# A change to a kernel

A Trainium2 kernel in raw Bass. Each change is traced through the code before it is run; then its result is given, and at the end why.

## The inputs

From the reference program:

~~~python
kernel_name = 'mk_cond_seq_d2_seqx_r2_331cf4'
~~~

The reference program's inputs, by name, type and shape:

~~~text
x: float32 [4, 1024, 512]
cond_1024: float32 [4, 512]
L0_cond_ln_g: float32 [512]
L0_cond_ln_b: float32 [512]
L0_cond_Wg: float32 [512, 512]
L0_cond_bg: float32 [512]
L0_cond_Wb: float32 [512, 512]
L0_cond_bb: float32 [512]
L0_cond_Wqkv: float32 [1536, 512]
L0_cond_bqkv: float32 [1536]
L0_cond_Wp: float32 [512, 512]
L0_cond_bp: float32 [512]
L0_cond_W1: float32 [2048, 512]
L0_cond_b1: float32 [2048]
L0_cond_W2: float32 [512, 2048]
L0_cond_b2: float32 [512]
L1_cond_g1: float32 [512]
L1_cond_w_ada1: float32 [1024, 512]
L1_cond_b_ada1: float32 [1024]
L1_cond_w_qkv: float32 [1536, 512]
L1_cond_b_qkv: float32 [1536]
L1_cond_w_proj: float32 [512, 512]
L1_cond_b_proj: float32 [512]
L1_cond_g2: float32 [512]
L1_cond_w_ada2: float32 [1024, 512]
L1_cond_b_ada2: float32 [1024]
L1_cond_w_fc1: float32 [2048, 512]
L1_cond_b_fc1: float32 [2048]
L1_cond_w_fc2: float32 [512, 2048]
L1_cond_b_fc2: float32 [512]
~~~

## The kernel

This version passes the check below. Parts that the changes do not touch are left out, as marked.

~~~python
from contextlib import ExitStack
from itertools import islice
import concourse.bass as bass
from concourse import mybir
FP32, BF16, F32R = mybir.dt.float32, mybir.dt.bfloat16, mybir.dt.float32r
ALU = mybir.AluOpType
ACT = mybir.ActivationFunctionType
AX = mybir.AxisListType
P = 128
B, T, D = 4, 1024, 512
H, HD = 16, 32
FF = 2048
TT = T // P
KC = D // P
FC = FF // P
HALF = 512
NJ = 4
NQ = H // NJ
STEPS = 8
CHUNKS = 16
RING = [t % 3 for t in range(60)] + [0, 1, 2, 1]
BACK = [next(d for d in range(1, 64) if RING[(t - d) % 64] == RING[t]) for t in range(64)]
LN_EPS, RMS_EPS, Q_EPS = 1e-5, 1e-6, 1e-5
MAGIC = 12582912.0
# ... lines 25 to 31 stand in the diff
    def mark(self, ins):
        self.n += 1
        return ins.then_inc(self.sem, 1)
    def wait(self):
        self.eng.wait_ge(self.sem, self.start + self.n)
    def wait_alone(self):
        self.wait()
        self.eng.sem_inc(self.sem, 1)
        self.n += 1
    def close(self):
        assert self.n == self.total, f"{self.n} instructions are marked, {self.total} stated"
class Semaphores:
    def __init__(self, nc):
        self.nc, self.all = nc, []
    def new(self, name):
        self.all.append(self.nc.alloc_semaphore(name))
        return self.all[-1]
    def clear(self):
        self.nc.clear_and_free_semaphores(self.all)
        self.nc.all_engine_barrier()
def identity(pool, tile, sem):
    pool.memset(tile, 0.0).then_inc(sem, 1)
    pool.wait_ge(sem, 1)
    pool.affine_select(out=tile, in_=tile, compare_op=ALU.not_equal, fill=1.0, base=0,
# ... lines 56 to 234 stand in the diff
    EXP_CREDIT = max(BACK)
    MX_CREDIT = max(BACK)
    ROUNDS = 3
    PV_CREDIT = 4 * ROUNDS
    SET = NJ + 1 + 1 + ROUNDS + 1
# ... lines 240 to 243 left out
        sb = lambda n, s, d: ctx.enter_context(nc.sbuf_tensor(name + n, s, d))
        sem = lambda n: sems.new(name + n)
        self.nc, self.scale, self.out_scale, self.ident = nc, scale, out_scale, ident
        self.qh, self.ql, self.kh, self.kl = stage
        self.staged, self.values, self.tok = staged, values, tok
# ... lines 249 to 256 left out
        self.sum = sb("sum", [P, self.NS, HALF], FP32)
        self.ones = sb("unit", [P, HD], FP32)
        self.ots = sb("ots", [P, 2, HALF], FP32)
# ... lines 260 to 274 left out
        self.s_pv = sem("pv")
# ... lines 276 to 284 left out
        ch = Chain(pool, self.s_set)
# ... lines 286 to 326 left out
        for dst, at, src in ((self.q, 0, self.qh), (self.q, 1, self.qh), (self.q, 2, self.ql),
                             (self.k, 0, self.kh), (self.k, 1, self.kl), (self.k, 2, self.kh)):
# ... lines 329 to 355 left out
    def sums(self, pool, k, N, u):
        for r in range(self.ROUNDS):
            n = 2 * self.ROUNDS * N + self.ROUNDS * u + r
            tile = self.sum[:, (2 * self.ROUNDS * k + self.ROUNDS * u + r) % self.NS, :]
            kt = 3 * r
            pool.wait_ge(self.s_exp, CHUNKS * N + TT * u + kt + 1 + 1 + self.EXP_CREDIT)
            pool.wait_ge(self.s_pv, n - self.NS + 1 + self.PV_CREDIT)
            pair = pool.tensor_tensor(tile, self.key_tile(u, kt), self.key_tile(u, kt + 1), ALU.add)
            if kt + 2 < TT:
                pair.then_inc(self.s_part, 1)
                pool.wait_ge(self.s_part, 2 * (2 * N + u) + r + 1)
                pool.wait_ge(self.s_exp, CHUNKS * N + TT * u + kt + 2 + 1 + self.EXP_CREDIT)
                pool.tensor_tensor(tile, tile, self.key_tile(u, kt + 2), ALU.add).then_inc(self.s_sum, 1)
            else:
                pair.then_inc(self.s_sum, 1)
# ... lines 371 to 383 left out
        at = CHUNKS * j + c
# ... lines 385 to 394 left out
        at = CHUNKS * j + n
# ... lines 396 to 405 left out
        at = 2 * self.ROUNDS * k + self.ROUNDS * u + r
# ... lines 407 to 490 left out
        with self.nc.allow_low_precision(reason="what fp32r leaves of an fp32 value fits fp32r"):
# ... lines 492 to 519 left out
def layer0(nc, ins, mod, x_in, x_out, ss1, ident, ps):
    ctx, sems = ExitStack(), Semaphores(nc)
    with ctx:
        sb = lambda n, s, d: ctx.enter_context(nc.sbuf_tensor("a_" + n, s, d))
        sem = lambda n: sems.new("a_" + n)
# ... lines 525 to 531 stand in the diff
        tok = hT[:, :].rearrange("p (t d) -> p t d", t=TT)
        stage = [sb(n, [P, KC, T], F32R) for n in ("qh", "ql", "kh", "kl")]
        late = [t[:, :, :].bitcast(FP32).rearrange("p k t -> p (k t)") for t in stage]
        wp = late[0][:, 0:KC * D].rearrange("p (k n) -> p k n", k=KC)
        mod_r = late[0][:, KC * D:(KC + 2) * D].rearrange("p (i d) -> p i d", i=2)
        bp = late[0][:, (KC + 2) * D:(KC + 3) * D]
# ... lines 538 to 549 stand in the diff
        s_var, s_sd = sem("var"), sem("sd_ok")
        s_z = sem("z")
        s_tr, s_trA, s_trD = sem("tr"), sem("trA"), sem("trD")
        s_qk, s_hi, s_lo = sem("qk"), sem("hi"), sem("lo")
        s_vp, s_val = sem("vp"), sem("val")
# ... lines 555 to 590 stand in the diff
                                     mod[bass.ds(b, 1), :, :].rearrange("a i d -> a (i d)").broadcast_to([P, 2 * D])).then_inc(s_late, 16)
# ... lines 592 to 597 stand in the diff
                sp.sem_inc(s_store, 16)
                batches(sp, first, batch)
# ... lines 600 to 607 stand in the diff
                    for t in range(TT):
# ... lines 609 to 626 stand in the diff
                    att.credits_pe(pe)
                def batch(b, last):
                    for v in range(2 * UN + TT):
                        if v < 2:
                            pe.wait_ge(s_trA, KC * b + KC // 2 * (v + 1))
                            pe.wait_ge(s_trD, KC * b + KC // 2 * (v + 1))
# ... lines 633 to 637 left out
                        for k in range(KC):
                            if v < 2 * UN:
                                m, c = UNITS[v]
                                lhs, rhs = w[:, k, m * P:(m + 1) * P], hT_f[:, k, c * HALF:(c + 1) * HALF]
# ... lines 642 to 644 left out
                            mm = pe.matmul(ps[:, bank(v), :], lhs, rhs, start=k == 0, stop=k == KC - 1)
# ... lines 646 to 652 stand in the diff
                    pe.wait_ge(att.s_o, 2 * H * (b + 1) + 2)
                    for n, (c, k) in enumerate(HALVES):
                        for i in range(4):
                            mm = pe.transpose(ps[:, n, i * P:(i + 1) * P], tok[:, 4 * c + i, k * P:(k + 1) * P], ident)
                        mm.then_inc(s_op, 1)
# ... lines 658 to 660 left out
                    for t in range(TT):
                        for k in range(KC):
                            mm = pe.matmul(ps[:, t, :], oT[:, k, t * P:(t + 1) * P], wp[:, k, :],
                                           start=k == 0, stop=k == KC - 1)
                        mm.then_inc(s_y, 1)
                    if not last:
                        front(b + 1, b)
                batches(pe, first, batch)
            @block.scalar
            def _(act):
                def roots(b):
# ... lines 672 to 683 stand in the diff
                    act.wait_ge(s_w, 16 * 3)
                    att.credits_act(act)
                def batch(b, last):
                    for v, (m, c) in enumerate(UNITS):
# ... lines 688 to 690 left out
                            act.wait_ge(s_ss, TT * b + 1)
# ... lines 692 to 698 stand in the diff
                            act.wait_ge(s_op, UN * b + n + 1)
                            act.activation(oT[:, k, c * HALF:(c + 1) * HALF], ps[:, n, :], ACT.Copy).then_inc(s_opA, 1)
                    if not last:
                        roots(b + 1)
                    for t in range(TT):
                        act.wait_ge(s_var1, TT * b + t + 1)
                        act.activation(sd[1][:, t:t + 1], mv[1][:, t, 1:2], ACT.Sqrt, bias=LN_EPS).then_inc(s_sd1, 1)
# ... lines 706 to 714 left out
            def _(dve):
# ... lines 716 to 725 left out
                def normalize(ch, b):
                    dve.wait_ge(s_sd, b + 1)
                    dve.wait_ge(s_var, b + 1)
                    ch.mark(dve.reciprocal(rs[0][:, :], sd[0][:, :]))
                    ch.wait()
                    for t in range(TT):
                        dve.tensor_scalar(xn[:, t, :], xn[:, t, :], mv[0][:, t, 0:1], rs[0][:, t:t + 1],
# ... lines 733 to 747 stand in the diff
                        stats(ch, t)
# ... lines 749 to 751 left out
                    dve.wait_ge(s_w, 16 * 3)
                def batch(b, last):
                    for v in range(2 * UN + TT):
                        if v < 2 * UN:
# ... lines 756 to 759 left out
                            dve.scalar_tensor_tensor(lo[:, m % KC, cols], ps[:, bank(v), :], bqk[:, m:m + 1],
                                                     hi[:, m % KC, cols], ALU.add, ALU.subtract).then_inc(s_lo, 1)
                        else:
                            t = v - 2 * UN
                            dve.wait_ge(s_ss, TT * b + 1)
                            dve.wait_ge(s_vp, TT * b + t + 1)
# ... lines 766 to 771 stand in the diff
                            dve.wait_ge(s_res, 16 * (b + 1))
                            dve.wait_ge(s_late, 48 * (b + 1))
                            if not last:
                                dve.wait_ge(s_x, 16 * (b + 2))
                        if i < TT:
                            dve.tensor_tensor(h1[:, i, :], h1[:, i, :], bp, ALU.add).then_inc(s_xb, 1)
# ... lines 778 to 789 left out
                    for t in range(TT + 2):
# ... lines 791 to 807 left out
                        if 1 <= t <= TT:
                            dve.wait_ge(s_var1, TT * b + t)
                            dve.tensor_scalar(xv[:, t - 1, :], h1[:, t - 1, :], mv[1][:, t - 1, 0:1], rs[1][:, t - 1:t],
                                              ALU.subtract, ALU.mult).then_inc(s_zt, 1)
                        if t >= 2:
                            dve.wait_ge(s_hb, TT * b + t - 1)
                            dve.tensor_tensor(h1[:, t - 2, :], h1[:, t - 2, :], xv[:, t - 2, :], ALU.add).then_inc(s_x1, 1)
# ... lines 815 to 820 stand in the diff
    ctx, sems = ExitStack(), Semaphores(nc)
    with ctx:
        sb = lambda n, s, d: ctx.enter_context(nc.sbuf_tensor("b_" + n, s, d))
        sem = lambda n: sems.new("b_" + n)
# ... lines 825 to 828 left out
        ones = sb("ones", [P, P], FP32)
# ... lines 830 to 840 left out
        late = [t[:, :, :].bitcast(FP32).rearrange("p k t -> p (k t)") for t in stage]
# ... lines 842 to 847 left out
        s_w, s_mod, s_late, s_one = sem("w_in"), sem("mod_in"), sem("late_in"), sem("one")
# ... lines 849 to 852 left out
        s_rnd = [sem(f"rnd{i}") for i in range(2)]
# ... lines 854 to 857 left out
        KINDS = {"X": (KC, sem("xt"), sem("xtc")),
                 "R": (2, sem("dr"), sem("drc")),
                 "QK": (UN, sem("qk"), sem("qf")),
                 "V": (TT, sem("vp"), sem("val")),
                 "T": (KC, sem("tt"), sem("ttc")),
                 "Y": (TT, sem("y"), sem("x2"))}
        s_val, s_x2, s_qf = KINDS["V"][2], KINDS["Y"][2], KINDS["QK"][2]
        att = Attention(nc, ctx, sems, "b_", float(HD) ** -0.5, 1.0, ident, stage, (s_hi, s_lo), xv, tok, ps)
# ... lines 866 to 883 left out
        MT = 10
# ... lines 885 to 924 left out
            def _(pool):
                def attend(b, last):
                    pool.wait_ge(s_val, TT * (b + 1))
                    att.run_pool(pool, b)
                def work(order, nxt, tail):
                    if tail is not None:
                        pool.wait_ge(s_late, 16 * (tail + 1))
                        pool.wait_ge(s_res, 16 * (tail + 1))
                        for t in range(TT):
                            pool.tensor_tensor(xv[:, t, :], xv[:, t, :], bp, ALU.add).then_inc(s_xb, 1)
                    if nxt is not None:
                        for v in range(OWN, UN):
                            pool.wait_ge(s_whole, (UN - OWN) * nxt + v - OWN + 1)
                            hi, lo = parts(v)
                            pool.tensor_tensor(lo, qf[:, v % 4, :], hi.bitcast(FP32), ALU.subtract).then_inc(s_lo, 1)
                att.setup_pool(pool)
                pool.memset(ones[:, :], 1.0).then_inc(s_one, 1)
                pool.sem_inc(s_xb, 1)
                pool.wait_ge(s_w, 16 * 4)
                rounds(pool, attend, work)
# ... lines 945 to 1162 left out
    ctx, sems = ExitStack(), Semaphores(nc)
    with ctx:
        sb = lambda n, s, d: ctx.enter_context(nc.sbuf_tensor("c_" + n, s, d))
        sem = lambda n: sems.new("c_" + n)
# ... lines 1167 to 1186 left out
        s_w1, s_w2, s_b, s_mod = sem("w1_in"), sem("w2_in"), sem("b_in"), sem("mod_in")
        s_x = [sem(f"xin{b}") for b in range(B)]
        s_ms, s_sd, s_rs = sem("ms_ok"), sem("sd"), sem("rs_ok")
        s_v = [sem(f"v_chain{i}") for i in range(2)]
        s_xn, s_xs, s_xb = sem("xn"), sem("xs"), sem("xb_ok")
        s_sc, s_rnd, s_q = ([sem(f"{a}{i}") for i in range(2)] for a in ("sc", "rnd", "q"))
# ... lines 1193 to 1195 left out
        def steps(eng, stages, before_loop=lambda: None):
# ... lines 1197 to 1210 left out
            def _(sp):
                for b in range(B):
                    sp.dma_start(x[:, TT * b:TT * (b + 1), :],
                                 x_in[b * T:(b + 1) * T, :].rearrange("(t p) d -> p t d", p=P)).then_inc(s_x[b], 16)
                    if b == 0:
                        sp.dma_start(mod_r[:, :, :, :].rearrange("p b i d -> p (b i d)"),
                                     rows(mod.rearrange("b i d -> (b i d)"), P)).then_inc(s_mod, 16)
                        sp.dma_start(w1[:, :, :], wq["fc1"]).then_inc(s_w1, 16)
                        for dst, n in ((b2, "b_fc2"), (b1, "b_fc1")):
                            sp.dma_start(dst[:, :], rows(ins[n], P)).then_inc(s_b, 16)
                        sp.dma_start(w2[:, :, :], wq["fc2"]).then_inc(s_w2, 16)
                def store(n, r):
                    sp.wait_ge(s_o, n + 1 + 1)
                    sp.dma_start(out[bass.ds(n * P, P), :], x[:, bass.ds(n, 1), :].rearrange("p a d -> p (a d)")).then_inc(s_st, 16)
                with sp.Fori(0, N) as n:
                    store(n, 0)
                sp.wait_ge(s_st, 16 * N)
# ... lines 1228 to 1230 left out
            def _(pool):
                pool.wait_ge(s_mod, 16)
                pool.wait_ge(s_b, 32)
                def shift(n, r):
                    pool.wait_ge(s_xn, n + 1)
                    pool.tensor_tensor(tk[:, r, :], tk[:, r, :], mt(n, 1), ALU.add).then_inc(s_xs, 1)
                def bias(n, r):
                    pool.tensor_tensor(xt(n), xt(n), b2[:, :], ALU.add).then_inc(s_xb, 1)
                steps(pool, ((4, shift), (4, bias)))
# ... lines 1240 to 1308 left out
                def done(i, n, k):
                    dve.wait_ge(s_v[i], CH * n + k)
# ... lines 1311 to 1363 left out
def build(nc, ins, x_in, x_out):
    ctx = ExitStack()
    with ctx:
        dram = lambda n, s, d: nc.dram_tensor(n, s, d).ap()
        mods = [dram(f"mod{i}", [B, 2, D], FP32) for i in range(3)]
        wq = {n: dram(f"wq_{n}", [P, k, c], BF16) for n, k, c in TERNARY}
        x1, x2 = dram("x1", [B * T, D], FP32), dram("x2", [B * T, D], FP32)
        ident = ctx.enter_context(nc.sbuf_tensor("ident", [P, P], FP32))
        identb = ctx.enter_context(nc.sbuf_tensor("identb", [P, P], BF16))
        dws = ctx.enter_context(nc.sbuf_tensor("dws", [P, len(TERNARY)], FP32))
        ss1 = ctx.enter_context(nc.sbuf_tensor("ss1", [P, B * TT], FP32))
        ss2 = ctx.enter_context(nc.sbuf_tensor("ss2", [P, B * TT], FP32))
        s_id = ctx.enter_context(nc.semaphore("ident_ok"))
        with nc.Block() as block:
            @block.gpsimd
            def _(pool):
                identity(pool, ident[:, :], s_id)
            @block.vector
            def _(dve):
                dve.wait_ge(s_id, 2)
                dve.tensor_copy(identb[:, :], ident[:, :]).then_inc(s_id, 1)
                dve.wait_ge(s_id, 3)
        prepare(nc, ins, mods, wq, dws)
        ps = ctx.enter_context(nc.psum_tensor("ps", [P, 8, HALF], FP32))
# ... lines 1388 to 1410 left out
    ins = {n: nc.dram_tensor("in_" + n, v.shape, mybir.dt.from_np(v.dtype), kind="ExternalInput").ap()
           for n, v in arrays.items()}
# ... lines 1413 to 1416 left out
~~~

## The check

Each version is built for the chip and then run in the instruction-level simulator with its race detector on. The run must end, and the outputs must be finite and agree with the reference within bounds. A version can fail by a data race, a semaphore race, a deadlock, NaN or inf, wrong values, a read of memory that it has not written, or a refusal by the build. The simulator fills memory that was never written with NaN and refuses most reads of bytes that still belong to an earlier tile.

## Change 1, to the kernel above

~~~diff
--- before.py
+++ after.py
@@ -25,7 +25,12 @@
 TERNARY = [("ada1", KC, 2 * D), ("ada2", KC, 2 * D), ("qkv", KC, 3 * D), ("proj", KC, D),
            ("fc1", KC, FF), ("fc2", FC, D)]
 W_AT = {name: i for i, (name, _, _) in enumerate(TERNARY)}
-PIECES = [(i, a, max(1, 2048 // n), n) for i, (_, k, n) in enumerate(TERNARY) for a in range(0, k, max(1, 2048 // n))]
+STREAMS = [("ada1", "ada2"), ("qkv", "proj"), ("fc1",), ("fc2",)]
+PIECES = [[(W_AT[name], a, max(1, 2048 // n), n) for name in names for _, k, n in [TERNARY[W_AT[name]]]
+           for a in range(0, k, max(1, 2048 // n))] for names in STREAMS]
+VECTORS = [("ln_g", KC), ("ln_b", KC), ("bg", KC), ("bb", KC), ("g1", KC), ("g2", KC), ("b_ada1", 2 * KC), ("b_ada2", 2 * KC)]
+ROW = {name: sum(n for _, n in VECTORS[:i]) for i, (name, _) in enumerate(VECTORS)}
+ROWS = sum(n for _, n in VECTORS)
 class Chain:
     def __init__(self, eng, sem, start=0, total=None):
         self.eng, self.sem, self.start, self.total, self.n = eng, sem, start, total, 0
@@ -56,179 +61,10 @@
                        pattern=[[-1, tile.shape[-1]]], channel_multiplier=1).then_inc(sem, 1)
 def rows(ap, n):
     return ap.rearrange("(a n) -> a n", a=1).broadcast_to([n, ap.shape[0]])
+class Pending:
+    mods = wq = dws = None
 def prepare(nc, ins, mods, wq, dws):
-    ctx, sems = ExitStack(), Semaphores(nc)
-    with ctx:
-        sb = lambda n, s, d: ctx.enter_context(nc.sbuf_tensor(n, s, d))
-        sem = lambda n: sems.new(n)
-        cT = sb("p_cT", [P, KC, B], FP32)
-        c4 = sb("p_c4", [B, D], FP32)
-        cq = sb("p_cq", [B, D], FP32)
-        cqT = sb("p_cqT", [P, KC, B], BF16)
-        cs = sb("p_cs", [B, 8], FP32)
-        wgb = sb("p_wgb", [P, 2, KC, D], FP32)
-        vec = sb("p_vec", [B, 6, D], FP32)
-        bada = sb("p_bada", [B, 2, 2 * D], FP32)
-        mod = sb("p_mod", [B, 3, 2, D], FP32)
-        gam = sb("p_gam", [B, D], FP32)
-        ident4 = sb("p_ident", [B, B], FP32)
-        ones = sb("p_ones", [P, P], FP32)
-        wf = [sb(f"p_wf{g}", [P, k, n], FP32) for g, (_, _, k, n) in enumerate(PIECES)]
-        NT = 4
-        wt = [sb(f"p_wt{g}", [P, 2048], BF16) for g in range(NT)]
-        junk = sb("p_junk", [P, 2048], BF16)
-        part = sb("p_part", [P, len(PIECES)], FP32)
-        inv = sb("p_inv", [P, len(TERNARY)], FP32)
-        ps = ctx.enter_context(nc.psum_tensor("p_ps", [P, 8, HALF], FP32))
-        s_small, s_wgb = sem("p_small"), sem("p_wgb_in")
-        s_win = [sem(f"p_win{g}") for g in range(len(PIECES))]
-        s_wout = [sem(f"p_wout{g}") for g in range(NT)]
-        s_id, s_one = sem("p_id"), sem("p_one")
-        s_gb, s_sumA, s_sumD, s_tot, s_inv = (sem(n) for n in ("p_gb", "p_sumA", "p_sumD", "p_tot", "p_inv_ok"))
-        s_rnd, s_tern, s_cT, s_cqT = sem("p_rnd"), sem("p_tern"), sem("p_cTps"), sem("p_cqT_ok")
-        s_emb, s_v, s_cq, s_mout, s_mod = sem("p_emb"), sem("p_v"), sem("p_cq_ok"), sem("p_mout"), sem("p_mod_ok")
-        of = [[g for g, piece in enumerate(PIECES) if piece[0] == i] for i in range(len(TERNARY))]
-        total = lambda i: ps[:, 1 if i % 2 else 3, i:i + 1]
-        flat = lambda g: wf[g][:, :, :].rearrange("p k n -> p (k n)")
-        tern = lambda g: wt[g % NT][:, 0:PIECES[g][2] * PIECES[g][3]]
-        with nc.Block() as block:
-            @block.sync
-            def _(sp):
-                small = [(cT[:, :, :], ins["cT"].rearrange("(k p) b -> p k b", p=P)), (c4[:, :], ins["c"])]
-                small += [(vec[:, i, :], rows(ins[n], B)) for i, n in
-                          enumerate(("ln_g", "ln_b", "bg", "bb", "g1", "g2"))]
-                small += [(bada[:, i, :], rows(ins[n], B)) for i, n in enumerate(("b_ada1", "b_ada2"))]
-                for dst, src in small:
-                    sp.dma_start(dst, src).then_inc(s_small, 16)
-                for i, n in enumerate(("wgT", "wbT")):
-                    sp.dma_start(wgb[:, i, :, :], ins[n].rearrange("(k p) n -> p k n", p=P)).then_inc(s_wgb, 16)
-                for g, (i, a, k, n) in enumerate(PIECES):
-                    sp.dma_start(wf[g][:, :, :], ins["w_" + TERNARY[i][0]][a * P:(a + k) * P, :]
-                                 .rearrange("(k p) n -> p k n", p=P)).then_inc(s_win[g], 16)
-                for i in range(3):
-                    sp.wait_ge(s_mod, i + 1)
-                    sp.dma_start(mods[i], mod[:, i, :, :]).then_inc(s_mout, 16)
-                sp.wait_ge(s_mout, 3 * 16)
-            @block.gpsimd
-            def _(pool):
-                identity(pool, ident4[:, :], s_id)
-                pool.memset(ones[:, :], 1.0).then_inc(s_one, 1)
-                for g, (i, a, k, n) in enumerate(PIECES):
-                    pool.wait_ge(s_tern, g + 1)
-                    pool.dma_start(wq[TERNARY[i][0]][:, a:a + k, :].rearrange("p k n -> p (k n)"), tern(g)).then_inc(s_wout[g % NT], 16)
-                for g in range(NT):
-                    pool.wait_ge(s_wout[g], 16 * len(range(g, len(PIECES), NT)))
-            @block.tensor
-            def _(pe):
-                pe.wait_ge(s_small, 16 * 10)
-                pe.wait_ge(s_wgb, 32)
-                for i in range(2):
-                    for k in range(KC):
-                        mm = pe.matmul(ps[0:B, i, :], cT[:, k, :], wgb[:, i, k, :], start=k == 0, stop=k == KC - 1)
-                mm.then_inc(s_gb, 1)
-                pe.wait_ge(s_id, 2)
-                pe.wait_ge(s_cq, 1)
-                for k in range(KC):
-                    mm = pe.transpose(ps[:, 2, k * B:(k + 1) * B], cq[:, k * P:(k + 1) * P], ident4[:, :])
-                mm.then_inc(s_cT, 1)
-                pe.wait_ge(s_one, 1)
-                for i in range(len(TERNARY)):
-                    if i == 1:
-                        pe.wait_ge(s_mod, 1)
-                    elif i > 1:
-                        pe.wait_ge(s_inv, i - 1)
-                    for g in of[i]:
-                        pe.wait_ge(s_sumA if g % 2 else s_sumD, g // 2 + 1)
-                        mm = pe.matmul(total(i), ones[:, :], part[:, g:g + 1], start=g == of[i][0], stop=g == of[i][-1])
-                    mm.then_inc(s_tot, 1)
-                    if 1 <= i <= 2:
-                        pe.wait_ge(s_cqT, 1)
-                        for j in range(2):
-                            for g in of[i - 1]:
-                                pe.wait_ge(s_tern, g + 1)
-                                _, a, k, n = PIECES[g]
-                                for m in range(k):
-                                    mm = pe.matmul(ps[0:B, 2 + 2 * i + j, :], cqT[:, a + m, :],
-                                                   tern(g)[:, m * n + j * D:m * n + (j + 1) * D],
-                                                   start=a + m == 0, stop=a + m == KC - 1)
-                        mm.then_inc(s_emb, 1)
-            @block.scalar
-            def _(act):
-                for i in range(len(TERNARY) + 1):
-                    for g in of[i] if i < len(TERNARY) else []:
-                        if g % 2:
-                            act.wait_ge(s_win[g], 16)
-                            if g > 1:
-                                act.wait_ge(s_sumA, g // 2)
-                            act.activation(junk[:, 0:PIECES[g][2] * PIECES[g][3]], flat(g), ACT.Abs,
-                                           accum_out=part[:, g:g + 1]).then_inc(s_sumA, 1)
-                    if i:
-                        act.wait_ge(s_inv, i)
-                        for g in of[i - 1]:
-                            act.activation(flat(g), flat(g), ACT.Identity, bias=MAGIC, scale=inv[:, i - 1:i]).then_inc(s_rnd, 1)
-            @block.vector
-            def _(dve):
-                ch = Chain(dve, s_v)
-                dve.wait_ge(s_small, 16 * 10)
-                ch.mark(dve.tensor_reduce(cs[:, 0:1], c4[:, :], AX.X, ALU.max, apply_absolute_value=True))
-                ch.wait()
-                ch.mark(dve.tensor_scalar(cs[:, 1:2], cs[:, 0:1], Q_EPS, None, ALU.max))
-                ch.wait()
-                ch.mark(dve.reciprocal(cs[:, 2:3], cs[:, 1:2]))
-                ch.mark(dve.tensor_scalar(cs[:, 4:5], cs[:, 1:2], 1.0 / 127.0, None, ALU.mult))
-                ch.wait()
-                ch.mark(dve.tensor_scalar(cs[:, 3:4], cs[:, 2:3], 127.0, None, ALU.mult))
-                ch.wait()
-                ch.mark(dve.tensor_scalar(cq[:, :], c4[:, :], cs[:, 3:4], MAGIC, ALU.mult, ALU.add))
-                ch.wait()
-                dve.tensor_scalar(cq[:, :], cq[:, :], MAGIC, None, ALU.subtract).then_inc(s_cq, 1)
-                dve.wait_ge(s_gb, 1)
-                ch.mark(dve.tensor_tensor(gam[:, :], ps[0:B, 0, :], vec[:, 2, :], ALU.add))
-                ch.mark(dve.tensor_tensor(mod[:, 0, 1, :], ps[0:B, 1, :], vec[:, 3, :], ALU.add))
-                ch.wait()
-                ch.mark(dve.tensor_tensor(mod[:, 0, 0, :], gam[:, :], vec[:, 0, :], ALU.mult))
-                ch.wait()
-                ch.mark(dve.tensor_tensor(gam[:, :], gam[:, :], vec[:, 1, :], ALU.mult))
-                ch.wait()
-                dve.tensor_tensor(mod[:, 0, 1, :], mod[:, 0, 1, :], gam[:, :], ALU.add).then_inc(s_mod, 1)
-                dve.wait_ge(s_cT, 1)
-                dve.tensor_copy(cqT[:, :, :], ps[:, 2, 0:KC * B].rearrange("p (k b) -> p k b", k=KC)).then_inc(s_cqT, 1)
-                def sums(i):
-                    for g in of[i]:
-                        dve.wait_ge(s_win[g], 16)
-                        if g % 2 == 0:
-                            dve.tensor_reduce(part[:, g:g + 1], flat(g), AX.X, ALU.add, apply_absolute_value=True).then_inc(s_sumD, 1)
-                    dve.wait_ge(s_tot, i + 1)
-                    ch.mark(dve.tensor_scalar(dws[:, i:i + 1], total(i), 1.0 / (TERNARY[i][1] * P * TERNARY[i][2]),
-                                              Q_EPS, ALU.mult, ALU.max))
-                    ch.wait()
-                    dve.reciprocal(inv[:, i:i + 1], dws[:, i:i + 1]).then_inc(s_inv, 1)
-                def ternary(i):
-                    for g in of[i]:
-                        dve.wait_ge(s_rnd, g + 1)
-                        if g >= NT:
-                            dve.wait_ge(s_wout[g % NT], 16 * (g // NT))
-                            if g < 2 * NT:
-                                dve.wait_ge(s_emb, PIECES[g - NT][0] + 1)
-                        ch.mark(dve.tensor_scalar(tern(g), flat(g), MAGIC, 1.0, ALU.subtract, ALU.min))
-                        ch.wait()
-                        dve.tensor_scalar(tern(g), tern(g), -1.0, None, ALU.max).then_inc(s_tern, 1)
-                def emb(i):
-                    dve.wait_ge(s_emb, i + 1)
-                    ch.mark(dve.tensor_tensor(cs[:, 5:6], cs[:, 4:5], dws[0:B, i:i + 1], ALU.mult))
-                    ch.wait()
-                    ch.mark(dve.scalar_tensor_tensor(gam[:, :], ps[0:B, 4 + 2 * i, :], cs[:, 5:6], bada[:, i, 0:D], ALU.mult, ALU.add))
-                    ch.mark(dve.scalar_tensor_tensor(mod[:, i + 1, 1, :], ps[0:B, 5 + 2 * i, :], cs[:, 5:6], bada[:, i, D:2 * D], ALU.mult, ALU.add))
-                    ch.wait()
-                    dve.scalar_tensor_tensor(mod[:, i + 1, 0, :], gam[:, :], 1.0, vec[:, 4 + i, :], ALU.add, ALU.mult).then_inc(s_mod, 1)
-                for i in range(len(TERNARY) + 1):
-                    if i < len(TERNARY):
-                        sums(i)
-                    if 2 <= i <= 3:
-                        emb(i - 2)
-                    if i:
-                        ternary(i - 1)
-        sems.clear()
+    Pending.mods, Pending.wq, Pending.dws = mods, wq, dws
 class Attention:
     LD = 6 * 16
     ST_CREDIT = NJ * CHUNKS
@@ -525,7 +361,18 @@
         w = sb("w", [P, KC, 3 * D], FP32)
         bqk = sb("bqk", [P, 2 * KC], FP32)
         bv = sb("bv", [P, D], FP32)
-        mod_p = sb("mod_p", [P, 2, KC], FP32)
+        mod_p = sb("mod_p", [P, 2 * B * KC], FP32)
+        mod_e = sb("mod_e", [P, 4 * B * KC], FP32)
+        mod_t = sb("mod_t", [4 * B * KC, P], FP32)
+        cT = sb("cT", [P, KC, B], FP32)
+        cqT = sb("cqT", [P, KC, B], BF16)
+        cam = sb("cam", [B, 1 + B], FP32)
+        cs = sb("cs", [P, 6, B], FP32)
+        vT = sb("vT", [P, ROWS], FP32)
+        emb = sb("emb", [P, 2, 2 * KC, B], FP32)
+        unit = sb("all_one", [P, P], FP32)
+        part = sb("part", [P, len(PIECES), max(len(g) for g in PIECES)], FP32)
+        inv = sb("inv", [P, len(TERNARY)], FP32)
         xv = sb("xv", [P, TT, D], FP32)
         hT = sb("hT", [P, KC * T], FP32)
         hT_f = hT[:, :].rearrange("p (k t) -> p k t", k=KC)
@@ -538,12 +385,15 @@
         oT = late[1].rearrange("p (k t) -> p k t", k=KC)
         h1 = late[2].rearrange("p (t d) -> p t d", t=TT)
         xn = late[3].rearrange("p (t d) -> p t d", t=TT)
+        wgb = late[0].rearrange("p (i k n) -> p i k n", i=2, k=KC)
+        c4 = late[1][0:B, 0:D]
+        vrow = late[1][0:ROWS, D:D + P]
         st = sb("st", [P, TT, 6], FP32)
         mv = [sb(f"mv{i}", [P, TT, 2], FP32) for i in range(2)]
         sd = [sb(f"sd{i}", [P, TT], FP32) for i in range(2)]
         rs = [sb(f"rs{i}", [P, TT], FP32) for i in range(2)]
         st1 = sb("st1", [P, TT, 6], FP32)
-        s_w, s_mod, s_late = sem("w_in"), sem("mod_in"), sem("late_in")
+        s_w, s_late = sem("w_in"), sem("late_in")
         s_x, s_res = sem("x_in"), sem("res_in")
         s_store = sem("store")
         s_vf, s_vt = sem("v_front"), sem("v_tail")
@@ -555,36 +405,74 @@
         s_op, s_opA, s_opD = sem("op"), sem("opA"), sem("opD")
         s_y, s_xb, s_h1 = sem("y"), sem("xb"), sem("h1")
         s_var1, s_sd1, s_zt, s_hb, s_x1, s_ss = (sem(n) for n in ("var1", "sd1_ok", "zt", "hb", "x1", "ss_ok"))
+        s_small, s_wgb, s_unit, s_cd, s_cb, s_vt_ps = (sem(n) for n in ("small", "wgb_in", "unit_ok", "cd", "cb", "vec_t"))
+        s_gb, s_mod0, s_mt0, s_rows0, s_pro = (sem(n) for n in ("gb", "mod0", "mod0_t", "rows0", "v_pro"))
+        s_mout, s_wl, s_wsum, s_tot, s_inv, s_wr = (sem(n) for n in ("mout", "wl", "wsum", "tot", "inv_ok", "wr"))
+        s_vw, s_clip, s_tern, s_wout = (sem(n) for n in ("v_weights", "clip", "tern", "wout"))
+        s_emb, s_ve, s_mode, s_mte, s_rowse = (sem(n) for n in ("emb", "v_emb", "mod_e", "mod_e_t", "rows_e"))
         UN = 2 * KC
         att = Attention(nc, ctx, sems, "a_", 1.0, float(D) ** -0.5, ident, stage, (s_hi, s_lo), xv, tok, ps)
+        mods, wq, dws = Pending.mods, Pending.wq, Pending.dws
+        pflat = att.p[:, :, :].rearrange("p a n -> p (a n)")
+        junk = att.ots[:, :, :].rearrange("p u n -> p (u n)").bitcast(BF16)
+        size = lambda g: g[2] * g[3]
+        piece = lambda b, j: pflat[:, sum(size(g) for g in PIECES[b][:j]):sum(size(g) for g in PIECES[b][:j + 1])]
+        done = lambda b: sum(len(g) for g in PIECES[:b])
+        tensors = lambda b: sum(len(s) for s in STREAMS[:b])
+        def ternary(b, j):
+            home = att.sum[:, :, :].rearrange("p a n -> p (a n)") if j == 0 else piece(b, j - 1)
+            return home.bitcast(BF16)[:, 0:size(PIECES[b][j])]
+        SUM_AT, TOT_AT, INV_AT, ROUND_AT, TERN_AT = 1, 7, 8, 9, 10
+        EMB_AT, MODE_AT, MTE_AT, ROWSE_AT = 15, 16, 17, 18
+        total = lambda i: ps[:, 7, 448 + i:449 + i]
+        emb_ps = ps[:, 7, 0:4 * B * KC].rearrange("p (i c b) -> p i c b", i=2, b=B)
+        mode_ps = ps[0:4 * B * KC, 7, P:2 * P]
+        vec_ps = ps[:, 7, 0:ROWS]
+        gb_ps = ps[:, 7, ROWS:ROWS + 2 * KC * B].rearrange("p (i c b) -> p i c b", i=2, b=B)
+        cam_ps = ps[:, 7, 2 * P - B:2 * P]
+        mod0_ps = ps[0:2 * B * KC, 7, 2 * P:3 * P]
+        across = lambda name, n=KC, at=0: vT[:, ROW[name] + at:ROW[name] + at + n].rearrange("p (c a) -> p c a", a=1).broadcast_to([P, n, B])
+        along = lambda i, n: cs[:, i, :].rearrange("p (a b) -> p a b", a=1).broadcast_to([P, n, B])
+        table = lambda t, i: t.rearrange("p (b i k) -> p i k b", b=B, i=2)[:, i, :, :]
+        mod_col = lambda b, i, k: mod_p[:, 2 * KC * b + KC * i + k:2 * KC * b + KC * i + k + 1]
         UNITS = [(m, c) for q in range(KC) for m in (q, KC + q) for c in range(2)]
         BANKS = (0, 1, 2, 6)
         bank = lambda v: BANKS[v % len(BANKS)]
         PRE = 8
-        MT = 18
+        MT = 20
         HALVES = [(c, k) for c in range(2) for k in range(KC)]
         def batches(eng, front, batch):
             front(0)
-            with eng.Fori(0, B - 1) as b:
-                batch(b, False)
-            batch(B - 1, True)
+            for b in range(B):
+                batch(b, b == B - 1)
         with nc.Block() as block:
             @block.sync
             def _(sp):
                 def front(b):
                     sp.dma_start(xn, x_in[bass.ds(b * T, T), :].rearrange("(t p) d -> p t d", p=P)).then_inc(s_x, 16)
-                    for i in range(2):
-                        with nc.allow_non_contiguous_dma(reason="512 values a batch"):
-                            sp.dma_start(mod_p[:, i, :], mod[bass.ds(b, 1), i, :].rearrange("a (k p) -> p (a k)", p=P)).then_inc(s_mod, 16)
+                def weights(b):
+                    for j, (i, a, k, n) in enumerate(PIECES[b]):
+                        sp.dma_start(piece(b, j).rearrange("p (k n) -> p k n", k=k),
+                                     ins["w_" + TERNARY[i][0]][a * P:(a + k) * P, :].rearrange("(k p) n -> p k n", p=P)).then_inc(s_wl, 16)
                 def first(b):
+                    sp.dma_start(c4, ins["c"]).then_inc(s_small, 16)
+                    sp.dma_start(cT[:, :, :], ins["cT"].rearrange("(k p) b -> p k b", p=P)).then_inc(s_small, 16)
+                    for name, n in VECTORS:
+                        sp.dma_start(vrow[ROW[name]:ROW[name] + n, :], ins[name].rearrange("(k p) -> k p", p=P)).then_inc(s_small, 16)
+                    for i, n in enumerate(("wgT", "wbT")):
+                        sp.dma_start(wgb[:, i, :, :], ins[n].rearrange("(k p) n -> p k n", p=P)).then_inc(s_wgb, 16)
                     front(0)
                     for dst, src in ((w[:, :, :], ins["wqkvT"].rearrange("(k p) n -> p k n", p=P)),
                                      (bqk[:, :], ins["bqk"]), (bv[:, :], rows(ins["bv"], P))):
                         sp.dma_start(dst, src).then_inc(s_w, 16)
+                    weights(0)
+                    sp.wait_ge(s_rows0, 1)
+                    sp.dma_start(mod.rearrange("b i (k p) -> (b i k) p", p=P), mod_t[0:2 * B * KC, :]).then_inc(s_mout, 16)
                 def batch(b, last):
                     def late():
                         if not last:
                             front(b + 1)
+                        sp.wait_ge(s_mout, 16)
                         sp.dma_start(h1, x_in[bass.ds(b * T, T), :].rearrange("(t p) d -> p t d", p=P)).then_inc(s_res, 16)
                         sp.dma_start(wp, ins["wpT"].rearrange("(k p) n -> p k n", p=P)).then_inc(s_late, 16)
                         sp.dma_start(mod_r.rearrange("p i d -> p (i d)"),
@@ -592,6 +480,9 @@
                         sp.dma_start(bp, rows(ins["bp"], P)).then_inc(s_late, 16)
                     att.first_loads(sp, b)
                     att.run_sp(sp, b, late)
+                    if not last:
+                        sp.wait_ge(att.s_pv, 2 * att.ROUNDS * H * (b + 1) + att.PV_CREDIT)
+                        weights(b + 1)
                     for t in range(TT):
                         sp.wait_ge(s_x1, TT * b + t + 1 + 1)
                         sp.dma_start(x_out[bass.ds(b * T + t * P, P), :], h1[:, t, :]).then_inc(s_store, 16)
@@ -600,8 +491,18 @@
                 sp.wait_ge(s_store, 16 * TT * B + 16)
             @block.gpsimd
             def _(pool):
+                pool.memset(unit[:, :], 1.0).then_inc(s_unit, 1)
+                pool.wait_ge(s_unit, 1)
                 att.setup_pool(pool)
                 def batch(b, last):
+                    for j, (i, a, k, n) in enumerate(PIECES[b]) if b else ():
+                        pool.wait_ge(s_tern, done(b) + j + 1)
+                        pool.dma_start(wq[TERNARY[i][0]][:, a:a + k, :].rearrange("p k n -> p (k n)"), ternary(b, j)).then_inc(s_wout, 16)
+                    if b == 0:
+                        pool.wait_ge(s_rowse, 1)
+                        for i in range(2):
+                            pool.dma_start(mods[i + 1].rearrange("b i (k p) -> (b i k) p", p=P),
+                                           mod_t[2 * B * KC * i:2 * B * KC * (i + 1), :]).then_inc(s_wout, 16)
                     pool.wait_ge(s_val, TT * (b + 1))
                     att.run_pool(pool, b)
                     pool.wait_ge(s_late, 48 * (b + 1))
@@ -609,18 +510,35 @@
                         pool.wait_ge(s_zt, TT * b + t + 1)
                         pool.tensor_tensor(h1[:, t, :], h1[:, t, :], mod_r[:, 1, :], ALU.add).then_inc(s_hb, 1)
                 batches(pool, lambda b: None, batch)
+                pool.wait_ge(s_wout, 16 * (2 + done(B) - done(1)))
             @block.tensor
             def _(pe):
                 def front(b, prior):
                     for n, (c, k) in enumerate(HALVES):
                         if k == 0:
                             pe.wait_ge(s_z, TT * b + 4 * (c + 1))
+                        if b == 0 and n == 7:
+                            pe.wait_ge(s_rows0, 1)
                         if prior is not None:
                             pe.wait_ge(s_h1, TT * prior + n + 1)
                         for i in range(4):
                             mm = pe.transpose(ps[:, n, i * P:(i + 1) * P], xn[:, 4 * c + i, k * P:(k + 1) * P], ident)
                         mm.then_inc(s_tr, 1)
                 def first(b):
+                    pe.wait_ge(s_small, 16 * (2 + len(VECTORS)))
+                    pe.transpose(vec_ps, vrow, ident[0:ROWS, 0:ROWS]).then_inc(s_vt_ps, 1)
+                    pe.wait_ge(s_unit, 1)
+                    pe.wait_ge(s_cd, 1)
+                    pe.matmul(cam_ps, unit[0:B, :], cam[:, 1:1 + B], start=True, stop=True).then_inc(s_cb, 1)
+                    pe.wait_ge(s_wgb, 32)
+                    for i in range(2):
+                        for c in range(KC):
+                            for k in range(KC):
+                                mm = pe.matmul(gb_ps[:, i, c, :], wgb[:, i, k, c * P:(c + 1) * P], cT[:, k, :],
+                                               start=k == 0, stop=k == KC - 1)
+                    mm.then_inc(s_gb, 1)
+                    pe.wait_ge(s_mod0, 1)
+                    pe.transpose(mod0_ps, mod_p[:, :], ident).then_inc(s_mt0, 1)
                     front(0, None)
                     pe.wait_ge(s_w, 16 * 3)
                     pe.wait_ge(att.s_set, att.SET)
@@ -646,7 +564,27 @@
                         mm.then_inc(s_qk if v < 2 * UN else s_vp, 1)
                         if 0 <= v - PRE < att.PRELUDE:
                             att.prelude_pe(pe, b, v - PRE)
+                        if v == TOT_AT:
+                            for j, (i, _, _, _) in enumerate(PIECES[b]):
+                                pe.wait_ge(s_wsum, done(b) + j + 1)
+                                mm = pe.matmul(total(i), unit[:, :], part[:, b, j:j + 1], start=j == 0 or PIECES[b][j - 1][0] != i,
+                                               stop=j + 1 == len(PIECES[b]) or PIECES[b][j + 1][0] != i)
+                            mm.then_inc(s_tot, 1)
+                        if b == 0 and v == EMB_AT:
+                            pe.wait_ge(s_tern, len(PIECES[0]))
+                            pe.wait_ge(s_inv, len(STREAMS[0]))
+                            for i in range(2):
+                                for c in range(2 * KC):
+                                    for k in range(KC):
+                                        mm = pe.matmul(emb_ps[:, i, c, :],
+                                                       ternary(0, 2 * i + k // 2)[:, k % 2 * 2 * D + c * P:k % 2 * 2 * D + (c + 1) * P],
+                                                       cqT[:, k, :], start=k == 0, stop=k == KC - 1)
+                            mm.then_inc(s_emb, 1)
+                        if b == 0 and v == MTE_AT:
+                            pe.wait_ge(s_mode, 1)
+                            pe.transpose(mode_ps, mod_e[:, :], ident).then_inc(s_mte, 1)
                         if v == MT:
+                            pe.wait_ge(s_rowse, 1)
                             att.m_transpose(pe, H * b, 1)
                     pe.wait_ge(s_val, TT * (b + 1))
                     att.run_pe(pe, b)
@@ -672,12 +610,12 @@
                     act.wait_ge(s_var, b + 1)
                     act.activation(sd[0][:, :], mv[0][:, :, 1], ACT.Sqrt, bias=LN_EPS).then_inc(s_sd, 1)
                 def modulate(b):
-                    act.wait_ge(s_mod, 32 * (b + 1))
+                    act.wait_ge(s_mod0, 1)
                     for n, (c, k) in enumerate(HALVES):
                         if k % 2 == 0:
                             act.wait_ge(s_tr, UN * b + n + 1)
                             act.activation(hT_f[:, k, c * HALF:(c + 1) * HALF], ps[:, n, :], ACT.Identity,
-                                           bias=mod_p[:, 1, k:k + 1], scale=mod_p[:, 0, k:k + 1]).then_inc(s_trA, 1)
+                                           bias=mod_col(b, 1, k), scale=mod_col(b, 0, k)).then_inc(s_trA, 1)
                 def first(b):
                     roots(0)
                     modulate(0)
@@ -692,7 +630,21 @@
                         hi = stage[0] if m < KC else stage[2]
                         act.activation(hi[:, m % KC, c * HALF:(c + 1) * HALF], ps[:, bank(v), :], ACT.Identity,
                                        bias=bqk[:, m:m + 1]).then_inc(s_hi, 1)
+                        j = v - SUM_AT
+                        if 0 <= j < len(PIECES[b]):
+                            act.wait_ge(s_wl, 16 * done(b + 1))
+                            if done(b) + j:
+                                act.wait_ge(s_wsum, done(b) + j)
+                            act.activation(junk[:, 0:size(PIECES[b][j])], piece(b, j), ACT.Abs,
+                                           accum_out=part[:, b, j:j + 1]).then_inc(s_wsum, 1)
+                        j = v - ROUND_AT
+                        if 0 <= j < len(PIECES[b]):
+                            i = PIECES[b][j][0]
+                            act.wait_ge(s_inv, tensors(b + 1))
+                            act.activation(piece(b, j), piece(b, j), ACT.Identity, bias=MAGIC, scale=inv[:, i:i + 1]).then_inc(s_wr, 1)
                     att.m_row(act, H * b, 0, 1)
+                    act.wait_ge(s_emb, 1)
+                    act.wait_ge(s_wout, 16 * (2 + done(b + 1) - done(1)))
                     att.run_act(act, b)
                     for n, (c, k) in enumerate(HALVES):
                         if k % 2 == 0:
@@ -733,15 +685,66 @@
                                           ALU.subtract, ALU.mult).then_inc(s_z, 1)
                     ch.close()
                 def modulate(b):
-                    dve.wait_ge(s_mod, 32 * (b + 1))
+                    dve.wait_ge(s_mod0, 1)
                     for n, (c, k) in enumerate(HALVES):
                         if k % 2 == 1:
                             dve.wait_ge(s_tr, UN * b + n + 1)
                             dve.tensor_scalar(hT_f[:, k, c * HALF:(c + 1) * HALF], ps[:, n, :],
-                                              mod_p[:, 0, k:k + 1], mod_p[:, 1, k:k + 1], ALU.mult, ALU.add).then_inc(s_trD, 1)
+                                              mod_col(b, 0, k), mod_col(b, 1, k), ALU.mult, ALU.add).then_inc(s_trD, 1)
+                def conditions():
+                    ch = Chain(dve, s_pro)
+                    dve.wait_ge(s_small, 16 * (2 + len(VECTORS)))
+                    ch.mark(dve.tensor_reduce(cam[:, 0:1], c4, AX.X, ALU.max, apply_absolute_value=True))
+                    ch.wait()
+                    dve.tensor_scalar(cam[:, 1:1 + B], ident[0:B, 0:B], cam[:, 0:1], None, ALU.mult).then_inc(s_cd, 1)
+                    dve.wait_ge(s_vt_ps, 1)
+                    ch.mark(dve.tensor_copy(vT[:, :], vec_ps))
+                    dve.wait_ge(s_cb, 1)
+                    ch.mark(dve.tensor_scalar(cs[:, 0, :], cam_ps, Q_EPS, None, ALU.max))
+                    ch.wait()
+                    ch.mark(dve.reciprocal(cs[:, 1, :], cs[:, 0, :]))
+                    ch.mark(dve.tensor_scalar(cs[:, 3, :], cs[:, 0, :], 1.0 / 127.0, None, ALU.mult))
+                    ch.wait()
+                    ch.mark(dve.tensor_scalar(cs[:, 2, :], cs[:, 1, :], 127.0, None, ALU.mult))
+                    ch.wait()
+                    ch.mark(dve.tensor_tensor(emb[:, 0, 0:KC, :], cT[:, :, :], along(2, KC), ALU.mult))
+                    ch.wait()
+                    ch.mark(dve.tensor_scalar(emb[:, 0, KC:2 * KC, :], emb[:, 0, 0:KC, :], MAGIC, None, ALU.add))
+                    ch.wait()
+                    ch.mark(dve.tensor_scalar(cqT[:, :, :], emb[:, 0, KC:2 * KC, :], MAGIC, None, ALU.subtract))
+                    dve.wait_ge(s_gb, 1)
+                    gam, bet = emb[:, 1, 0:KC, :], emb[:, 1, KC:2 * KC, :]
+                    ch.mark(dve.tensor_tensor(gam, gb_ps[:, 0, :, :], across("bg"), ALU.add))
+                    ch.mark(dve.tensor_tensor(bet, gb_ps[:, 1, :, :], across("bb"), ALU.add))
+                    ch.wait()
+                    ch.mark(dve.tensor_tensor(table(mod_p[:, :], 0), gam, across("ln_g"), ALU.mult))
+                    ch.mark(dve.tensor_tensor(gam, gam, across("ln_b"), ALU.mult))
+                    ch.wait()
+                    dve.tensor_tensor(table(mod_p[:, :], 1), bet, gam, ALU.add).then_inc(s_mod0, 1)
+                    dve.wait_ge(s_mt0, 1)
+                    dve.tensor_copy(mod_t[0:2 * B * KC, :], mod0_ps).then_inc(s_rows0, 1)
+                def embeddings():
+                    ch = Chain(dve, s_ve)
+                    dve.wait_ge(s_emb, 1)
+                    for i in range(2):
+                        ch.mark(dve.tensor_scalar(cs[:, 4 + i, :], cs[:, 3, :], dws[:, i:i + 1], None, ALU.mult))
+                    ch.wait()
+                    for i in range(2):
+                        ch.mark(dve.tensor_tensor(emb[:, i, :, :], emb_ps[:, i, :, :], along(4 + i, 2 * KC), ALU.mult))
+                    ch.wait()
+                    for i in range(2):
+                        ch.mark(dve.tensor_tensor(emb[:, i, 0:KC, :], emb[:, i, 0:KC, :], across(f"b_ada{i + 1}"), ALU.add))
+                    ch.wait()
+                    for i in range(2):
+                        t = mod_e[:, 2 * B * KC * i:2 * B * KC * (i + 1)]
+                        ch.mark(dve.scalar_tensor_tensor(table(t, 0), emb[:, i, 0:KC, :], 1.0, across(f"g{i + 1}"), ALU.add, ALU.mult))
+                        ch.mark(dve.tensor_tensor(table(t, 1), emb[:, i, KC:2 * KC, :], across(f"b_ada{i + 1}", KC, KC), ALU.add))
+                    ch.wait()
+                    dve.sem_inc(s_mode, 1)
                 def first(b):
                     att.credits_dve(dve)
                     dve.sem_inc(s_x1, 1)
+                    conditions()
                     dve.wait_ge(s_x, 16)
                     ch = Chain(dve, s_vf, 0, FRONT)
                     for t in range(TT):
@@ -766,6 +769,28 @@
                             dve.tensor_tensor(xv[:, t, :], ps[:, bank(v), :], bv[:, :], ALU.add).then_inc(s_val, 1)
                         if 0 <= v - PRE < att.PRELUDE:
                             att.prelude_dve(dve, b, v - PRE)
+                        if v == INV_AT:
+                            dve.wait_ge(s_tot, b + 1)
+                            for name in STREAMS[b]:
+                                i = W_AT[name]
+                                chw.mark(dve.tensor_scalar(dws[:, i:i + 1], total(i), 1.0 / (TERNARY[i][1] * P * TERNARY[i][2]),
+                                                           Q_EPS, ALU.mult, ALU.max))
+                                chw.wait()
+                                dve.reciprocal(inv[:, i:i + 1], dws[:, i:i + 1]).then_inc(s_inv, 1)
+                        j = v - TERN_AT
+                        if 0 <= j < len(PIECES[b]):
+                            dve.wait_ge(s_wr, done(b) + j + 1)
+                            if done(b) + j:
+                                dve.wait_ge(s_tern, done(b) + j)
+                            dve.tensor_scalar(piece(b, j), piece(b, j), MAGIC, 1.0, ALU.subtract, ALU.min).then_inc(s_clip, 1)
+                            dve.wait_ge(s_clip, done(b) + j + 1)
+                            dve.tensor_scalar(ternary(b, j), piece(b, j), -1.0, None, ALU.max).then_inc(s_tern, 1)
+                        if b == 0 and v == MODE_AT:
+                            embeddings()
+                        if b == 0 and v == ROWSE_AT:
+                            dve.wait_ge(s_mte, 1)
+                            dve.wait_ge(s_mout, 16)
+                            dve.tensor_copy(mod_t[:, :], mode_ps).then_inc(s_rowse, 1)
                     ch = Chain(dve, s_vf, FRONT * (b + 1), FRONT)
                     def spare(i):
                         if i == 0:
@@ -815,6 +840,7 @@
                         if 1 <= t <= TT:
                             dve.wait_ge(s_zt, TT * b + t)
                     cht.close()
+                chw = Chain(dve, s_vw)
                 batches(dve, first, batch)
         sems.clear()
 def layer1a(nc, ins, mod, wq, dws, x_in, x_out, ss1, ss2, ident, identb, ps):
~~~

### Trace

1. The hunks, in order.
 - Constants: `STREAMS` and nested `PIECES`; `VECTORS`, `ROW` and `ROWS`.
 - `prepare` becomes a holder that does no work. Its block, semaphores and PSUM tensor go.
 - layer0 buffers: `mod_p` [128,32], `mod_e` [128,64], `mod_t` [64,128], cT, cqT, cam, cs, vT, emb, unit, part and inv. `wgb`, `c4` and `vrow` are views of stages 0 and 1.
 - Many semaphores; PSUM views in bank 7; `MT` 18 to 20; batches unrolled.
 - SP: condition loads, `weights(b)` into `att.p`, and the store of mod.
 - Pool: stores of wq and mods.
 - PE: prologue in bank 7, totals at v=7, embeddings at 15, transpose at 17.
 - ACT: absolute sums at v=1.., rounding at v=9...
 - DVE: `conditions`, `embeddings`, inverses, ternary values and row copies.

2. Sizes. ada1 and ada2 give two pieces of 2048 each, so stream 0 has 4. qkv gives four of 1536 and proj one of 2048, so stream 1 has 5, or 8192 values. fc1 and fc2 give four of 2048 each. `done` is 0, 4, 9, 13, 17 and `tensors` is 0, 2, 4, 5, 6. `ROWS` = 6·4 + 2·8 = 40. In bank 7, vec takes columns 0–39, gb 40–71, cam 252–255, mod0 256–383, totals 448–453. Later emb takes 0–63 and mode 128–255. All stay inside 512. The shape of `att.p` is left out.

3. Do the tensor shapes fit? `vrow` [40,128] with the 40×40 identity gives [128,40]. `mod_p` [128,32] gives [32,128]. `mod_e` gives [64,128]. `unit[0:B,:]` against `cam[:,1:5]` broadcasts the four maxima over 128 partitions. wgb needs 2·4·512 = 4096 fp32, exactly one stage. The shapes fit.

4. Can the unit loop deadlock? First trip, b=0: ACT sums at v=1..4 and PE takes them at v=7. DVE inverts at v=8 after `s_tot` ≥ 1. ACT rounds at v=9..12 after `s_inv` ≥ 2. DVE makes ternary values at v=10..13, and PE reads them at v=15 with `s_tern` ≥ 4. DVE enters `embeddings` at v=16, PE transposes at 17, DVE copies at 18, and PE waits `s_rowse` at 20. Middle trip, b=1: sums v=1..5, total v=7, rounding 9..13, ternary 10..14, `s_wsum` up to 9 and `s_inv` ≥ 4. Last, b=3: `s_inv` ≥ 6, `s_tern` up to 17. Each of these waits names an earlier unit's work, so no cycle appears.

5. DMA counts. `s_small` is waited at its full 160 for ten DMAs, `s_wgb` at 32, and `s_wl` at 64, 144, 208, 272, all full totals. `s_wout` for batch 0 is 32 (two mods stores), then 112, 176 and 240. Pool's last wait is 16·(2+17−4) = 240. Each is the total issued by that point, so no partial fill can satisfy it.

6. Are `att.p` and `att.sum` free for attention? ACT waits `s_emb` and the full `s_wout` before `run_act`. Pool's sums wait for `s_exp`, which follows. SP waits `att.s_pv` ≥ 96(b+1)+12 before the next weights; the increment lines are left out. Nothing printed breaks this.

7. Who writes `mod` before `mod_r` reads it? SP stores `mod_t` after `s_rows0`, and `late` waits `s_mout` ≥ 16. The second write of `mod_t` also waits `s_mout`. Both orders hold.

8. Bank 7 in the prologue. PE: `pe.transpose(vec_ps, ...).then_inc(s_vt_ps, 1)`, then waits on `s_unit` and `s_cd`, then `pe.matmul(cam_ps, ...)`. DVE: the diagonal multiply increments `s_cd`, then `wait_ge(s_vt_ps, 1)` and `tensor_copy(vT[:, :], vec_ps)`. Does anything make the cam matmul wait for the copy? `s_cd` can become 1 before the copy is issued. The copy increments `s_pro`, on which PE never waits. So PE writes columns 252–255 of bank 7 while DVE may read columns 0–39 of bank 7, on all 128 partitions. The Trainium skill's PSUM page says a TensorE write and a VectorE read on one bank and quadrant collide even at disjoint columns. The bytes differ but the bank does not, and no edge runs either way. The suspicion stands.

9. Is the timing close? Both are released by the same point: DVE goes straight from the multiply to the copy, and PE goes to its matmul on that multiply's completion. No long transfer lies between them.

10. The same pattern again: PE's gb matmuls write bank 7 after `wait_ge(s_wgb, 32)` only. DVE reads `cam_ps` in bank 7 after `s_cb`. No semaphore tells PE that this read, or the vT copy, has finished. The first PE wait that covers them is `s_mod0`, after the gb matmuls. The long wgb load may separate them in time, but it gives no order.

11. Did the removed code treat banks otherwise? `total` alternated between banks 3 and 1, and PE waited `s_mod` or `s_inv` before reusing one, so its reads and writes stayed in separate or ordered banks. The new prologue lacks that separation.

12. Other bank 7 uses. Totals at v=7 follow the v=1 waits on all of `s_trA` and `s_trD`. Embeddings wait `s_inv` ≥ 2, so the totals have been read. The mode transpose waits `s_mode`. `m_transpose` waits `s_rowse`. `front` at n=7 waits `s_rows0`. These close.

13. In `conditions`, `gam` is read for table 0 and overwritten by the next DVE instruction without a wait; the removed code had one there. This is only a lesser doubt.

14. Weighing: counts, shapes and deadlock trace clean. The unordered pair from step 8 comes in the first instructions of layer0, before any value could go wrong. The forecast is a PSUM bank conflict between the cam matmul and the vector copy, with the gb matmuls against the cam read behind it. The remaining doubt is whether the detector counts disjoint columns of one bank.

Verdict before the run: it fails with a data race (chance of passing: 35 in 100).

### Result

The version failed with a data race.

~~~text
PsumBankConflict: PSUM bank conflict (core 0): PE WRITE(ps) and the earlier DVE READ(ps) both use PSUM bank 7, partitions 0-31, and nothing orders them: the earlier instruction is DVE instruction #4 and engine PE is only synchronized with DVE instructions through #3.
Prior Instruction I-13063 : DVE TensorCopy wait:S[a_vec_t]>=1 out=[dt.float32@a_vT_set:[[40, 128], [1, 40]]] in=[dt.float32@ps_set+3584:[[4096, 128], [1, 40]]]  update:S[a_v_pro]++1
Current Instruction I-3111 :  PE Matmult wait:S[a_cd]>=1 out=[dt.float32@ps_set+3836:[[4096, 128], [1, 4]]] in=[dt.float32@a_cam_set+1:[[5, 4], [1, 4]], dt.float32@a_all_one_set:[[128, 4], [1, 128]]] start_tensor_calc=True stop_tensor_calc=True tile_size=(32, 128) tile_position=(0, 0)  update:S[a_cb]++1
~~~

## Trying a fix

Steps 8 and 10 found this: PE's `cam_ps` write at `ps_set+3836` follows only `a_cd`, hence DVE #3, while DVE #4 reads bank 7. PE needs `s_pro` ≥ 2 there, and ≥ 3 before the gb matmuls, covering the `cam_ps` read.

~~~diff
--- before.py
+++ after.py
@@ -530,6 +530,8 @@
                     pe.wait_ge(s_unit, 1)
                     pe.wait_ge(s_cd, 1)
+                    pe.wait_ge(s_pro, 2)
                     pe.matmul(cam_ps, unit[0:B, :], cam[:, 1:1 + B], start=True, stop=True).then_inc(s_cb, 1)
                     pe.wait_ge(s_wgb, 32)
+                    pe.wait_ge(s_pro, 3)
                     for i in range(2):
                         for c in range(KC):
~~~

The second `s_pro` mark is the vector copy and the third is the `cam_ps` read, so both waits cover their readers. Mark 3 follows PE's first wait through `s_cb`, and marks 4 and 5 follow DVE's own wait for 3, so no uncounted increment races. Neither wait names later PE work. The risk is a second fault in the left-out attention lines, over bank 7, `att.ots` or `att.p`. Chance of passing: 66 in 100.

The patched version passed the check.

The pass confirms that the two waits clear the reported conflict and leave nothing else the check catches; the patched version was not run on a chip. The patch cures the fault and gives up only the overlap of PE's two writes with DVE's reads. The second wait, needed by the code, was not tested alone. By the code, issuing the vector copy before the diagonal multiply would also order the first pair; that was not run, and the `cam_ps` read would still need its wait.

## Why change 1 failed

The deciding rule is in the Trainium skill's PSUM page and in the message: conflicts go by bank and quadrant, not by bytes. Before the change, `prepare` put its first results in banks 0, 1 and 2, and PE waited for `s_mod` or `s_inv` before it reused bank 1 or 3.

A chip could be harmed: the page measures such overlap as `PSUM_COLLISION` with wrong read data. Whether these short accesses overlap was not run.

The trace in hindsight. The forecast was right, and by the real cause. Step 8 decided it. The recounts hold: 17 pieces, `ROWS` 40, columns 252–255, `s_wout` 32, 112, 176 and 240. The result settles step 14's doubt, since the checker does count disjoint columns of one bank. Step 10's second fault, the gb matmuls against the `cam_ps` read, is real by the code but unnamed by the message; the patched version orders that pair too. Step 13's missing wait on `gam` remains in the patched version, and the check accepts it. Step 6 rested on left-out `att.s_pv` increments, and step 12 on the left-out bank of `m_transpose`.

To carry over. When a change packs several small PSUM results into one bank, list each VectorE or ScalarE access to that bank and find the TensorE wait that covers it before the next TensorE write to the same bank and quadrant, even at disjoint columns. A semaphore raised by the instruction just before the access does not cover the access.
